# A change to a kernel

A Trainium2 kernel in raw Bass. Each change is traced through the code before it is run; then its result is given, and at the end why.

## The inputs

From the reference program:

~~~python
kernel_name = 'mk_gnn_resnorm_d4_gnn_r32_58aa83'
~~~

The reference program's inputs, by name, type and shape:

~~~text
x: float32 [3125, 128]
src: int32 [100000]
dst: int32 [100000]
edge_attr_9: float32 [100000, 9]
edge_weight: float32 [100000]
L0_gnn_gate_W: float32 [128, 128]
L0_gnn_gate_b: float32 [128]
L0_gnn_W1: float32 [128, 128]
L0_gnn_b1: float32 [128]
L0_gnn_W2: float32 [128, 128]
L0_gnn_b2: float32 [128]
L1_gnn_W: float32 [128, 128]
L1_gnn_b: float32 [128]
L2_gnn_W0: float32 [128, 256]
L2_gnn_b0: float32 [256]
L2_gnn_W1: float32 [256, 256]
L2_gnn_b1: float32 [256]
L2_gnn_W2: float32 [256, 256]
L2_gnn_b2: float32 [256]
L2_gnn_W3: float32 [256, 128]
L2_gnn_b3: float32 [128]
L3_gnn_w0: float32 [32, 1, 32]
L3_gnn_w1: float32 [32, 1, 32]
L3_gnn_w2: float32 [32, 1, 32]
L3_gnn_w3: float32 [32, 1, 32]
L3_gnn_w4: float32 [32, 1, 32]
~~~

## The kernel

This version passes the check below.

~~~python
from contextlib import ExitStack
import concourse.bass as bass
from concourse import mybir
F32 = mybir.dt.float32
BF16 = mybir.dt.bfloat16
F16 = mybir.dt.float16
I32 = mybir.dt.int32
U32 = mybir.dt.uint32
ALU = mybir.AluOpType
ACT = mybir.ActivationFunctionType
AX = mybir.AxisListType
RMAX = bass.bass_isa.ReduceOp.max
RADD = bass.bass_isa.ReduceOp.add
P = 128
D = 128
N = 3125
E = 100000
NB = -(-N // P)
LAST = N - (NB - 1) * P
CW = 512
NCH = -(-N // CW)
GT = 4
NG = -(-E // (P * GT))
NT = NG * GT
WIN = 24
SW = N + WIN + 3
NLOOP = NB
FAR = 8192
HB = 13
CODES = NB * WIN
EXACT = 256
NJ = 9
LN_EPS = 1e-5
NPARTS = 3
ROWW = NPARTS * D
NEIGHBORS = 10.0
class Counter:
    def __init__(self, sem):
        self.sem, self.value = sem, 0
class Engine:
    def __init__(self):
        self.steps = []
    def wait(self, *tokens):
        for token in tokens:
            if token is not None:
                self.steps.append(lambda e, t=token: e.wait_ge(t[0], t[1]))
    def run(self, fn, counter=None, by=1):
        if counter is None:
            self.steps.append(fn)
            return None
        counter.value += by
        self.steps.append(lambda e: fn(e).then_inc(counter.sem, by))
        return (counter.sem, counter.value)
    def chain(self, counter, *fns):
        token = None
        for fn in fns:
            self.wait(token)
            token = self.run(fn, counter)
        return token
    def emit(self, engine):
        self.flag = None
        for step in self.steps:
            step(engine)
def chunk_shape(c):
    if (c + 1) * CW <= N:
        return CW // P, P, CW
    assert N - c * CW == LAST
    return 1, LAST, LAST
def build_program(nc, a):
    with ExitStack() as ctx:
        def sb(name, shape, dt):
            return ctx.enter_context(nc.sbuf_tensor(name, shape, dt))
        def counter(name):
            return Counter(ctx.enter_context(nc.semaphore(name)))
        pe, dve, act, pool, sp = Engine(), Engine(), Engine(), Engine(), Engine()
        narrow_tab = [nc.dram_tensor(f"narrow_tab{i}", (N, ROWW), BF16, kind="Internal").ap() for i in range(2)]
        wide_tab = [nc.dram_tensor(f"wide_tab{i}", (N, 2 * ROWW), BF16, kind="Internal").ap() for i in range(2)]
        x_tab = [nc.dram_tensor(f"x_tab{i}", (N, D), F32, kind="Internal").ap() for i in range(3)]
        offset_tab = nc.dram_tensor("offset_tab", (P, NT), F32, kind="Internal").ap()
        S = sb("S", [P, NB, SW], BF16)
        U = sb("U", [P, NB * 2 * ROWW // 2], F32)
        agg_sb = sb("agg_sb", [P, 2, CW], F32)
        val = sb("val", [P, CW // P, D], F32)
        xres = sb("xres", [P, CW // P, D], F32)
        parts = sb("parts", [P, CW // P, NPARTS, D], BF16)
        w_sb = sb("w_sb", [P, 2, 2 * D], F32)
        bias_sb = sb("bias_sb", [P, 2 * D], F32)
        dinv = sb("dinv", [P, NB], F32)
        base_i = sb("base_i", [P, NG], I32)
        bn = sb("bn", [P, CW // P, 6], F32)
        mv = sb("mv", [P, CW // P, 2], F32)
        rstd = sb("rstd", [P, CW // P], F32)
        flag_f = sb("flag_f", [P, 8], F32)
        flag_i = sb("flag_i", [P, 1], I32)
        ones = sb("ones", [P, 1], BF16)
        one_f = sb("one_f", [P, 1], F32)
        deg_sb = sb("deg_sb", [P, NB], F32)
        def carve(region, at, shape, dt):
            size = 1
            for s in shape:
                size *= s
            words = -(-size * (2 if dt in (BF16, F16) else 4) // 4)
            view = region[:, at:at + words]
            if dt != F32:
                view = view.bitcast(dt)
            view = view[:, 0:size]
            if len(shape) == 2:
                view = view.rearrange("p (a b) -> p a b", a=shape[0])
            if len(shape) == 3:
                view = view.rearrange("p (a b c) -> p a b c", a=shape[0], b=shape[1])
            return view, at + words
        at = 0
        src_i, at = carve(U, at, [NT], I32)
        dst_i, at = carve(U, at, [NT], I32)
        code_f, at = carve(U, at, [NT], F32)
        lo_f, at = carve(U, at, [NT], F32)
        off_f, at = carve(U, at, [NT], F32)
        code_iota, at = carve(U, at, [CODES], F16)
        lo_iota, at = carve(U, at, [P], F16)
        base_f, at = carve(U, at, [NG], F32)
        group_min, at = carve(U, at, [NG], F32)
        ident, at = carve(U, at, [P], BF16)
        code_hot, at = carve(U, at, [2 * GT, CODES], BF16)
        lo_hot, at = carve(U, at, [2, GT, P], BF16)
        window, at = carve(U, at, [2, CODES], BF16)
        assert at <= U.shape[1], at
        U_bf = U[:, :].bitcast(BF16)
        NRING = 4
        at = 0
        acc, at = carve(U, at, [SW], F32)
        e_w, at = carve(U, at, [NT], F32)
        rows, at = carve(U, at, [NRING, GT, D], F32)
        gather_idx, at = carve(U, at, [NT], U32)
        e_off, at = carve(U, at, [NT], F32)
        win_iota, at = carve(U, at, [WIN], F32)
        hot, at = carve(U, at, [2, GT, WIN], F32)
        hot_w, at = carve(U, at, [2, GT, WIN], F32)
        k_at = U.shape[1] - NJ * D
        assert at <= k_at, at
        S_words = S[:, :, :].rearrange("p h d -> p (h d)").bitcast(F32)
        at = 0
        acc_j, at = carve(S_words, at, [NJ, SW], F32)
        attr, at = carve(S_words, at, [NT, NJ], F32)
        coef0, at = carve(S_words, at, [GT * NJ, WIN], F32)
        coef1, at = carve(S_words, at, [GT * NJ, WIN], F32)
        coef = [coef0, coef1]
        path_w, at = carve(S_words, at, [3, D // 4], F32)
        path_c, at = carve(S_words, at, [NJ, 4], F32)
        K_mat, at = carve(U, k_at, [NJ, D], F32)
        at = SW + NT
        g_src, at = carve(U, at, [NT + NLOOP], U32)
        g_dst_i, at = carve(U, at, [NT + NLOOP], I32)
        g_dst, at = carve(U, at, [NT + NLOOP], F32)
        g_iota, at = carve(U, at, [CW], F32)
        g_hot, at = carve(U, at, [CW], F32)
        g_zero, at = carve(U, at, [CW], BF16)
        g_rows, at = carve(U, at, [2 * ROWW], BF16)
        g_idx, at = carve(U, at, [1], U32)
        assert at <= k_at, at
        pa = ctx.enter_context(nc.psum_tensor("pa", [P, 4, 512], F32))
        pw = ctx.enter_context(nc.psum_tensor("pw", [P, 2, 512], F32))
        pd = ctx.enter_context(nc.psum_tensor("pd", [P, 512], F32))
        s_edges = counter("s_edges")
        s_const = counter("s_const")
        s_zero = counter("s_zero")
        s_prep = counter("s_prep")
        s_pred = counter("s_pred")
        s_code = counter("s_code")
        s_lo = counter("s_lo")
        s_win = counter("s_win")
        s_wcopy = counter("s_wcopy")
        s_wadd = counter("s_wadd")
        s_deg = counter("s_deg")
        s_sqrt = counter("s_sqrt")
        s_esrc = counter("s_esrc")
        s_off = counter("s_off")
        s_u = [counter(f"s_u{i}") for i in range(5)]
        s_w = counter("s_w")
        s_b = counter("s_b")
        s_agg = counter("s_agg")
        s_aggc = counter("s_aggc")
        s_out = counter("s_out")
        s_v = counter("s_v")
        s_a = counter("s_a")
        s_xl = counter("s_xl")
        s_xs = counter("s_xs")
        s_ps = counter("s_ps")
        s_eload = counter("s_eload")
        s_eload2 = counter("s_eload2")
        s_lane = counter("s_lane")
        s_kmat = counter("s_kmat")
        s_xt = [counter(f"s_xt{i}") for i in range(2)]
        s_accz = counter("s_accz")
        s_rows = [counter(f"s_rows{i}") for i in range(NRING)]
        s_hot = counter("s_hot")
        s_seg = counter("s_seg")
        s_accd = counter("s_accd")
        s_g_load = counter("s_g_load")
        s_g_vec = counter("s_g_vec")
        s_g_pool = counter("s_g_pool")
        s_g_col = counter("s_g_col")
        s_g_rows = counter("s_g_rows")
        s_g_mm = counter("s_g_mm")
        s_g_tick = counter("s_g_tick")
        s_g_done = counter("s_g_done")
        t_dst = sp.run(lambda e: e.dma_start(dst_i, a["dst"][:, 0:NT]), s_edges, 16)
        t_src = act.run(lambda e: e.dma_start(src_i, a["src"][:, 0:NT]), s_esrc, 16)
        def clear(engine, lo, hi):
            return engine.run(lambda e: e.memset(S[:, lo:hi, :].rearrange("p h d -> p (h d)").bitcast(F32), 0.0),
                              s_zero)
        pool.run(lambda e: e.iota(code_iota, pattern=[[1, CODES]], base=0, channel_multiplier=0,
                                  allow_small_or_imprecise_dtypes=True), s_const)
        pool.run(lambda e: e.iota(lo_iota, pattern=[[1, P]], base=0, channel_multiplier=0,
                                  allow_small_or_imprecise_dtypes=True), s_const)
        pool.run(lambda e: e.memset(ones[:, :], 1.0), s_const)
        pool.run(lambda e: e.memset(one_f[:, :], 1.0), s_const)
        t_id = pool.run(lambda e: e.memset(ident, 0.0), s_const)
        pool.wait(t_id)
        t_const = pool.run(lambda e: e.affine_select(out=ident, in_=ident, compare_op=ALU.not_equal, fill=1.0,
                                                     base=0, pattern=[[-1, P]], channel_multiplier=1), s_const)
        clear(pool, 0, 12)
        t_clear = clear(dve, 12, NB)
        dve.wait(t_dst)
        t = dve.run(lambda e: e.tensor_copy(off_f, dst_i), s_prep)
        dve.wait(t)
        t = dve.run(lambda e: e.tensor_reduce(group_min, off_f.rearrange("p (g t) -> p g t", t=GT), AX.X, ALU.min),
                    s_prep)
        dve.wait(t)
        t_gmin = dve.run(lambda e: e.tensor_scalar(group_min, group_min, -1.0, None, ALU.mult), s_prep)
        pool.wait(t_gmin)
        t_base = pool.run(lambda e: e.partition_all_reduce(base_f, group_min, P, RMAX), s_pred)
        dve.wait(t_src, t_gmin)
        t_hi = dve.run(lambda e: e.tensor_scalar(dst_i, src_i, 7, None, ALU.arith_shift_right), s_prep)
        dve.wait(t_hi)
        t_code = dve.run(lambda e: e.tensor_copy(code_f, dst_i), s_prep)
        t_lo = dve.run(lambda e: e.tensor_scalar(src_i, src_i, P - 1, None, ALU.bitwise_and), s_prep)
        dve.wait(t_lo)
        t_lof = dve.run(lambda e: e.tensor_copy(lo_f, src_i), s_prep)
        dve.wait(t_base)
        t = dve.run(lambda e: e.tensor_scalar(base_f, base_f, -1.0, None, ALU.mult), s_prep)
        dve.wait(t)
        t_basei = dve.run(lambda e: e.tensor_copy(base_i[:, :], base_f), s_prep)
        off_g = off_f.rearrange("p (g t) -> p g t", t=GT)
        dve.run(lambda e: e.tensor_tensor(off_g, off_g, base_f.unsqueeze(2).to_broadcast([P, NG, GT]), ALU.subtract),
                s_prep)
        beyond = lo_hot.rearrange("p a b c -> p (a b c)").bitcast(F32)[:, 0:NT // 2]
        for h in range(2):
            half = off_f[:, h * (NT // 2):(h + 1) * (NT // 2)]
            dve.wait((s_prep.sem, s_prep.value))
            dve.run(lambda e, half=half: e.tensor_scalar(beyond, half, float(WIN), float(FAR), ALU.is_ge, ALU.mult),
                    s_prep)
            dve.wait((s_prep.sem, s_prep.value))
            t_off = dve.run(lambda e, half=half: e.tensor_tensor(half, half, beyond, ALU.add), s_prep)
        dve.wait(t_off)
        t_codes = dve.run(lambda e: e.scalar_tensor_tensor(out=code_f, in0=code_f, scalar=float(WIN), in1=off_f,
                                                           op0=ALU.mult, op1=ALU.add), s_prep)
        sp.wait(t_off)
        t_offs = sp.run(lambda e: e.dma_start(offset_tab, off_f), s_off, 16)
        dve.wait(t_const, (s_zero.sem, s_zero.value))
        for h in range(NB):
            n = P if h < NB - 1 else LAST
            t_diag = dve.run(lambda e, h=h, n=n: e.tensor_copy(S[0:n, h, h * P:h * P + n], ident[0:n, 0:n]), s_zero)
        def one_hots(g):
            if g >= 2:
                dve.wait((s_win.sem, g - 1))
            for t in range(GT):
                col = slice(GT * g + t, GT * g + t + 1)
                dve.run(lambda e, t=t, col=col: e.tensor_scalar(lo_hot[:, g % 2, t], lo_iota, lo_f[:, col], None,
                                                                ALU.is_equal), s_lo)
                dve.run(lambda e, t=t, col=col: e.tensor_scalar(code_hot[:, (g % 2) * GT + t], code_iota,
                                                                code_f[:, col], None, ALU.is_equal), s_code)
        def add_window(g):
            pool.wait((s_wcopy.sem, g + 1))
            if g:
                pool.wait((s_wadd.sem, g))
            def step(e):
                first = e.value_load(base_i[0:1, g:g + 1], min_val=0, max_val=N - 1)
                place = S[:, :, bass.ds(first, WIN)]
                return e.tensor_tensor(place, place, window[:, g % 2].rearrange("p (h w) -> p h w", w=WIN), ALU.add)
            pool.run(step, s_wadd)
        dve.wait(t_codes)
        pool.wait(t_basei, t_diag)
        for g in range(NG):
            b = g % 2
            one_hots(g)
            pe.wait((s_lo.sem, GT * (g + 1)), (s_code.sem, GT * (g + 1)))
            if g >= 2:
                pe.wait((s_wcopy.sem, g - 1))
            for t in range(GT):
                for bank, (h0, h1) in enumerate(((0, HB), (HB, NB))):
                    last = t == GT - 1 and bank == 1
                    pe.run(lambda e, b=b, t=t, bank=bank, h0=h0, h1=h1: e.matmul(
                        pa[:, 2 * b + bank, 0:(h1 - h0) * WIN], lo_hot[:, b, t],
                        code_hot[:, b * GT + t, h0 * WIN:h1 * WIN], start=(t == 0), stop=(t == GT - 1)),
                        s_win if last else None)
            act.wait((s_win.sem, g + 1))
            if g >= 2:
                act.wait((s_wadd.sem, g - 1))
            act.run(lambda e, b=b: e.activation(window[:, b, 0:HB * WIN], pa[:, 2 * b, 0:HB * WIN], ACT.Copy))
            act.run(lambda e, b=b: e.activation(window[:, b, HB * WIN:CODES], pa[:, 2 * b + 1, 0:CODES - HB * WIN],
                                                ACT.Copy), s_wcopy)
            add_window(g)
        t_S = (s_wadd.sem, NG)
        pe.wait(t_S, t_const)
        for d in range(NB):
            m = P if d < NB - 1 else LAST
            for h in range(NB):
                k = P if h < NB - 1 else LAST
                last = d == NB - 1 and h == NB - 1
                pe.run(lambda e, d=d, m=m, h=h, k=k: e.matmul(pd[0:m, d:d + 1], S[0:k, h, d * P:d * P + m],
                                                              ones[0:k, :], start=(h == 0), stop=(h == NB - 1)),
                       s_deg if last else None)
        t_deg = (s_deg.sem, 1)
        dve.wait(t_codes)
        t = dve.run(lambda e: e.memset(deg_sb[:, :], 0.0), s_prep)
        dve.wait(t, t_deg)
        dve.run(lambda e: e.tensor_copy(deg_sb[:, 0:NB - 1], pd[:, 0:NB - 1]), s_prep)
        t = dve.run(lambda e: e.tensor_copy(deg_sb[0:LAST, NB - 1:NB], pd[0:LAST, NB - 1:NB]), s_prep)
        dve.wait(t)
        dve.run(lambda e: e.tensor_reduce(flag_f[:, 0:1], deg_sb[:, :], AX.X, ALU.max), s_prep)
        t = dve.run(lambda e: e.tensor_reduce(flag_f[:, 1:2], deg_sb[:, :], AX.X, ALU.add), s_prep)
        pool.wait(t)
        pool.run(lambda e: e.partition_all_reduce(flag_f[:, 2:3], flag_f[:, 0:1], P, RMAX), s_pred)
        t = pool.run(lambda e: e.partition_all_reduce(flag_f[:, 3:4], flag_f[:, 1:2], P, RADD), s_pred)
        dve.wait(t)
        dve.run(lambda e: e.tensor_scalar(flag_f[:, 4:5], flag_f[:, 2:3], float(EXACT), None, ALU.is_ge), s_prep)
        t = dve.run(lambda e: e.tensor_scalar(flag_f[:, 5:6], flag_f[:, 3:4], float(E + N), None, ALU.not_equal),
                    s_prep)
        dve.wait(t)
        t = dve.run(lambda e: e.tensor_tensor(flag_f[:, 6:7], flag_f[:, 4:5], flag_f[:, 5:6], ALU.max), s_prep)
        dve.wait(t)
        t_flag = dve.run(lambda e: e.tensor_copy(flag_i[:, :], flag_f[:, 6:7]), s_prep)
        engines = {"pe": pe, "dve": dve, "act": act, "pool": pool, "sp": sp}
        def load_flag(engine):
            engine.wait(t_flag)
            def step(e):
                engine.general = e.value_load(flag_i[0:1, 0:1], min_val=0, max_val=1)
            engine.run(step)
        for engine in (pe, dve, pool, sp):
            load_flag(engine)
        def begin(engine, general):
            def step(e):
                engine.guard = e.If(engine.general > 0) if general else e.If(engine.general < 1)
                engine.guard.__enter__()
            engine.run(step)
        def end(engine):
            def step(e):
                engine.guard.__exit__(None, None, None)
            engine.run(step)
        tiles_done = [0]
        general_bank = [None]
        def general_prepare(u_read):
            begin(sp, True)
            sp.wait(u_read)
            sp.run(lambda e: e.dma_start(g_src, a["src"].bitcast(U32)), s_g_load, 16)
            t = sp.run(lambda e: e.dma_start(g_dst_i, a["dst"]), s_g_load, 16)
            end(sp)
            begin(dve, True)
            dve.wait(u_read, t)
            dve.run(lambda e: e.tensor_copy(g_dst, g_dst_i), s_g_vec)
            end(dve)
            begin(pool, True)
            pool.wait(u_read)
            pool.run(lambda e: e.memset(g_zero, 0.0), s_g_pool)
            end(pool)
        def general_chunk(c, tiles, out, done, table=None, row_at=0, coef=None, ready=None):
            width = chunk_shape(c)[2]
            first = tiles_done[0]
            tiles_done[0] += tiles
            f32 = coef is not None
            hot = (g_hot if f32 else g_hot.bitcast(BF16))[:, 0:width]
            row_len = table.shape[1] if table is not None else 0
            row = (g_rows.bitcast(F32) if f32 else g_rows)[:, 0:row_len]
            t_prepared = (s_g_vec.sem, s_g_vec.value)
            t_before = (s_g_done.sem, s_g_done.value) if s_g_done.value else None
            begin(pool, True)
            pool.wait(t_before)
            if table is None:
                pool.run(lambda e: e.memset(g_rows, 1.0), s_g_pool)
            t_iota = pool.run(lambda e: e.iota(g_iota, pattern=[[1, CW]], base=c * CW, channel_multiplier=0,
                                               allow_small_or_imprecise_dtypes=True), s_g_pool)
            if table is not None:
                pool.wait(ready)
                def gather(e):
                    with e.Fori(0, tiles) as i:
                        e.wait_ge(s_g_col.sem, i * 2 + (2 * first + 1))
                        e.sem_inc(s_g_tick.sem, 1)
                        e.indirect_dma_start(row, None, table, bass.IndirectOffsetOnAxis(ap=g_idx, axis=0)) \
                            .then_inc(s_g_rows.sem, 16)
                pool.run(gather)
            end(pool)
            rows_first = s_g_rows.value
            if table is not None:
                s_g_rows.value += 16 * tiles
            def one_hots(e):
                with e.Fori(0, tiles) as i:
                    e.wait_ge(s_g_mm.sem, i + (first + 1))
                    e.tensor_copy(g_idx, g_src[:, bass.ds(i, 1)]).then_inc(s_g_col.sem, 1)
                    if f32:
                        ins = e.tensor_scalar(hot, g_iota[:, 0:width], g_dst[:, bass.ds(i, 1)],
                                              coef(i), ALU.is_equal, ALU.mult)
                    else:
                        ins = e.tensor_scalar(hot, g_iota[:, 0:width], g_dst[:, bass.ds(i, 1)], None, ALU.is_equal)
                    ins.then_inc(s_g_col.sem, 1)
            begin(dve, True)
            dve.wait(t_prepared, t_iota)
            dve.run(one_hots)
            end(dve)
            def products(e):
                if first == 0:
                    e.sem_inc(s_g_mm.sem, 1)
                e.matmul(out, g_zero[:, 0:P], g_zero[:, 0:width], start=True, stop=False, skip_group_check=True)
                with e.Fori(0, tiles) as i:
                    e.wait_ge(s_g_col.sem, i * 2 + (2 * first + 2))
                    if table is not None:
                        e.wait_ge(s_g_rows.sem, i * 16 + (rows_first + 16))
                    if f32:
                        ins = e.matmul(out, row, hot, start=False, stop=False, skip_group_check=True)
                    elif table is None:
                        ins = e.matmul(out, g_rows[:, 0:P], hot, start=False, stop=False, skip_group_check=True)
                    else:
                        for part in range(NPARTS):
                            at = row_at + part * D
                            ins = e.matmul(out, row[:, at:at + D], hot, start=False, stop=False,
                                           skip_group_check=True)
                    ins.then_inc(s_g_mm.sem, 1)
                ins = e.matmul(out, g_zero[:, 0:P], g_zero[:, 0:width], start=False, stop=True,
                               skip_group_check=True)
                ins.then_inc(s_g_done.sem, 1)
                if done is not None:
                    e.wait_ge(s_g_done.sem, t_done[1])
                    e.sem_inc(done.sem, 1)
            s_g_done.value += 1
            t_done = (s_g_done.sem, s_g_done.value)
            begin(pe, True)
            pe.wait(t_iota, general_bank[0])
            pe.run(products)
            end(pe)
            return t_done
        general_prepare(t_flag)
        for c in range(NCH):
            nq, m, width = chunk_shape(c)
            t = general_chunk(c, NT + NLOOP, pa[:, 0, 0:width], None)
            begin(dve, True)
            dve.wait(t)
            t = dve.run(lambda e, width=width: e.tensor_copy(g_hot[0:1, 0:width], pa[0:1, 0, 0:width]), s_g_vec)
            end(dve)
            begin(pe, True)
            pe.wait(t)
            for q in range(nq):
                t = pe.run(lambda e, q=q, m=m: e.matmul(pd[0:m, q:q + 1], g_hot[0:1, q * P:q * P + m],
                                                        one_f[0:1, :], start=True, stop=True),
                           s_g_done if q == nq - 1 else None)
            end(pe)
            begin(dve, True)
            dve.wait(t)
            general_bank[0] = dve.run(lambda e, nq=nq, m=m, c=c: e.tensor_copy(
                deg_sb[0:m, c * (CW // P):c * (CW // P) + nq], pd[0:m, 0:nq]), s_g_vec)
            end(dve)
        begin(dve, True)
        dve.wait(general_bank[0])
        end(dve)
        dve.wait(t_flag)
        t = dve.run(lambda e: e.tensor_scalar(dinv[:, :], deg_sb[:, :], 1.0, None, ALU.max), s_prep)
        act.wait(t)
        t = act.run(lambda e: e.activation(dinv[:, :], dinv[:, :], ACT.Sqrt), s_sqrt)
        dve.wait(t)
        t_dinv = dve.run(lambda e: e.reciprocal(dinv[:, :], dinv[:, :]), s_prep)
        def wait_v(value=None):
            return (s_v.sem, s_v.value)
        state = {
            "unit": 0,
            "out_read": [None, None],
            "agg_free": [None] * 4,
            "agg_sb_read": None,
            "w_read": None,
            "bias_read": None,
            "u_read": t_flag,
            "x_read": None,
            "val_stored": None,
            "parts_stored": None,
        }
        def load_weights(src, nin, nout, bias):
            sp.wait(state["w_read"])
            w = sp.run(lambda e: e.dma_start(w_sb[:, 0:nin, 0:nout * D], src), s_w, 16)
            sp.wait(state["bias_read"])
            b = None
            if bias is not None:
                b = sp.run(lambda e: e.dma_start(bias_sb[:, 0:nout * D], bias), s_b, 16)
            return w, b
        def load_residual(table, c):
            nq, rows_n, n = chunk_shape(c)
            sp.wait(state["x_read"])
            src = table[c * CW:c * CW + n, :].rearrange("(q p) d -> p q d", p=rows_n)
            return sp.run(lambda e: e.dma_start(xres[0:rows_n, 0:nq, :], src), s_xl, 16)
        def dinv_of(c):
            nq, rows_n, _ = chunk_shape(c)
            return dinv[0:rows_n, c * (CW // P):c * (CW // P) + nq].unsqueeze(2).to_broadcast([rows_n, nq, D])
        def split_and_store(c, buf, table, half):
            nq, r, n = chunk_shape(c)
            v = buf[0:r, 0:nq, :]
            part = [parts[0:r, 0:nq, i, :] for i in range(NPARTS)]
            act.wait(wait_v(), state["parts_stored"])
            t0 = act.run(lambda e: e.activation(part[0], v, ACT.Copy), s_a)
            dve.wait(t0)
            t1 = dve.run(lambda e: e.tensor_tensor(v, v, part[0], ALU.subtract), s_v)
            act.wait(t1)
            t2 = act.run(lambda e: e.activation(part[1], v, ACT.Copy), s_a)
            dve.wait(t2)
            t3 = dve.run(lambda e: e.tensor_tensor(part[2], v, part[1], ALU.subtract), s_v)
            sp.wait(t3)
            dest = table[c * CW:c * CW + n, half * ROWW:(half + 1) * ROWW].rearrange("(q p) w -> p q w", p=r)
            state["parts_stored"] = sp.run(
                lambda e: e.dma_start(dest, parts[0:r, 0:nq].rearrange("p q a d -> p q (a d)")), s_ps, 16)
        def layer_norm(c):
            nq, r, _ = chunk_shape(c)
            start = wait_v()
            dve.wait(start)
            for q in range(nq):
                t = dve.run(lambda e, q=q: e.bn_stats(bn[0:r, q, :], val[0:r, q, :]), s_v)
            dve.wait(t)
            for q in range(nq):
                t = dve.run(lambda e, q=q: e.bn_aggr(mv[0:r, q, :], bn[0:r, q, :]), s_v)
            dve.wait(t)
            t = dve.run(lambda e: e.tensor_scalar(rstd[0:r, 0:nq], mv[0:r, 0:nq, 1], LN_EPS, None, ALU.add), s_v)
            act.wait(t)
            t = act.run(lambda e: e.activation(rstd[0:r, 0:nq], rstd[0:r, 0:nq], ACT.Sqrt), s_a)
            dve.wait(t)
            t = dve.run(lambda e: e.reciprocal(rstd[0:r, 0:nq], rstd[0:r, 0:nq]), s_v)
            dve.wait(t)
            for q in range(nq):
                dve.run(lambda e, q=q: e.tensor_scalar(val[0:r, q, :], val[0:r, q, :], mv[0:r, q, 0:1],
                                                       rstd[0:r, q:q + 1], ALU.subtract, ALU.mult), s_v)
        def store_val(c, table):
            nq, r, n = chunk_shape(c)
            sp.wait(wait_v())
            dest = table[c * CW:c * CW + n, :].rearrange("(q p) d -> p q d", p=r)
            state["val_stored"] = sp.run(lambda e: e.dma_start(dest, val[0:r, 0:nq, :]), s_xs, 16)
        def product(c, lhs_of, rhs_of, nin, t_w, wait_for):
            nq, r, _ = chunk_shape(c)
            bank = state["unit"] % 2
            state["unit"] += 1
            pe.wait(t_w, wait_for, state["out_read"][bank])
            for q in range(nq):
                for i in range(nin):
                    last = q == nq - 1 and i == nin - 1
                    lhs, rhs = lhs_of(i, q, r), rhs_of(i)
                    t = pe.run(lambda e, q=q, i=i, lhs=lhs, rhs=rhs: e.matmul(
                        pw[0:r, bank, q * D:(q + 1) * D], lhs, rhs, start=(i == 0), stop=(i == nin - 1)),
                        s_out if last else None)
            return bank, t
        def dstep(fn, *tokens):
            dve.wait(wait_v() if s_v.value else None, *tokens)
            return dve.run(fn, s_v)
        def out_view(c, bank):
            nq, r, _ = chunk_shape(c)
            return pw[0:r, bank, 0:nq * D].rearrange("p (q d) -> p q d", d=D)
        def bias_of(c, half):
            nq, r, _ = chunk_shape(c)
            return bias_sb[0:r, half * D:(half + 1) * D].unsqueeze(1).to_broadcast([r, nq, D])
        def views(c):
            nq, r, _ = chunk_shape(c)
            return val[0:r, 0:nq, :], xres[0:r, 0:nq, :]
        def epilogue_conv(c, half, bank, t_out, t_b, table_out, relu, residual, x_out):
            v, x = views(c)
            out, dv = out_view(c, bank), dinv_of(c)
            state["out_read"][bank] = dstep(lambda e: e.tensor_tensor(v, out, dv, ALU.mult), t_out,
                                            state["val_stored"])
            state["bias_read"] = dstep(lambda e: e.tensor_tensor(v, v, bias_of(c, half), ALU.add), t_b)
            if residual is None:
                dstep(lambda e: e.scalar_tensor_tensor(out=v, in0=v, scalar=0.0, in1=dv, op0=ALU.max, op1=ALU.mult))
                split_and_store(c, val, table_out, half)
                return
            if relu:
                state["x_read"] = dstep(lambda e: e.scalar_tensor_tensor(out=v, in0=v, scalar=0.0, in1=x,
                                                                         op0=ALU.max, op1=ALU.add), residual)
            else:
                state["x_read"] = dstep(lambda e: e.tensor_tensor(v, v, x, ALU.add), residual)
            layer_norm(c)
            store_val(c, x_out)
        def load_parts(table, nhalf):
            view = U_bf[:, 0:NB * nhalf * ROWW].rearrange("p (h w) -> p h w", w=nhalf * ROWW)
            begin(sp, False)
            sp.wait(state["u_read"], state["parts_stored"])
            tokens = []
            per = NB // 5
            for i in range(5):
                full = per if i < 4 else per - 1
                h0 = i * per
                src = table[h0 * P:(h0 + full) * P, 0:nhalf * ROWW].rearrange("(h p) w -> p h w", p=P)
                t = sp.run(lambda e, src=src, h0=h0, full=full: e.dma_start(view[:, h0:h0 + full, :], src),
                           s_u[i], 16)
                if i == 4:
                    tail = table[(NB - 1) * P:N, 0:nhalf * ROWW]
                    t = sp.run(lambda e: e.dma_start(view[0:LAST, NB - 1, :], tail), s_u[i], 16)
                tokens.append(t)
            end(sp)
            return view, tokens, per
        def convolution(table_in, nin, nout, weights, bias, table_out=None, relu=False, x_in=None, x_out=None):
            t_w, t_b = load_weights(weights, nin, nout, bias)
            general_prepare(state["u_read"])
            view, t_parts, per = load_parts(table_in, nin)
            t_table = state["parts_stored"]
            t_x = [load_residual(x_in, 0) if x_in is not None else None]
            def aggregate(c, i):
                width = chunk_shape(c)[2]
                bank = 2 * (c % 2) + i
                pe.wait(state["agg_free"][bank])
                begin(pe, False)
                for h in range(NB):
                    k = P if h < NB - 1 else LAST
                    if h % per == 0 and c == 0 and i == 0:
                        pe.wait(t_parts[h // per])
                    for part in range(NPARTS):
                        at = i * ROWW + part * D
                        first, last = h == 0 and part == 0, h == NB - 1 and part == NPARTS - 1
                        t = pe.run(lambda e, h=h, k=k, at=at, first=first, last=last: e.matmul(
                            pa[:, bank, 0:width], view[0:k, h, at:at + D], S[0:k, h, c * CW:c * CW + width],
                            start=first, stop=last), s_agg if last else None)
                end(pe)
                general_bank[0] = None
                general_chunk(c, NT + NLOOP, pa[:, bank, 0:width], s_agg, table_in, row_at=i * ROWW, ready=t_table)
                return t
            def copy_sums(c, i, t_sums):
                width, bank = chunk_shape(c)[2], 2 * (c % 2) + i
                act.wait(t_sums, state["agg_sb_read"])
                t = act.run(lambda e: e.activation(agg_sb[:, i, 0:width], pa[:, bank, 0:width], ACT.Copy), s_aggc)
                state["agg_free"][bank] = t
                return t
            def finish(c, t_copied):
                for half in range(nout):
                    bank, t_out = product(c, lambda i, q, r: agg_sb[:, i, q * P:q * P + r],
                                          lambda i, half=half: w_sb[:, i, half * D:(half + 1) * D],
                                          nin, t_w, t_copied)
                    state["agg_sb_read"] = state["w_read"] = t_out
                    epilogue_conv(c, half, bank, t_out, t_b, table_out, relu, t_x[0], x_out)
                if x_in is not None and c + 1 < NCH:
                    t_x[0] = load_residual(x_in, c + 1)
            pending = None
            for c in range(NCH):
                t_sums = [aggregate(c, 0)]
                if pending is not None:
                    finish(*pending)
                if nin == 2:
                    t_sums.append(aggregate(c, 1))
                copied = [copy_sums(c, i, t) for i, t in enumerate(t_sums)]
                state["u_read"] = t_sums[-1]
                pending = (c, copied[-1])
            finish(*pending)
        def gate():
            t_w, t_b = load_weights(a["gate_w"], 1, 1, a["gate_b"])
            t_read = [None, None]
            def one_chunk(c):
                n = chunk_shape(c)[2]
                sp.wait(t_read[c % 2])
                t_xt = sp.run(lambda e, c=c, n=n: e.dma_start(agg_sb[:, c % 2, 0:n], a["x_t"][:, c * CW:c * CW + n]),
                              s_xt[c % 2], 16)
                t_x = load_residual(a["x"], c)
                bank, t_out = product(c, lambda i, q, r, c=c: agg_sb[:, c % 2, q * P:q * P + r],
                                      lambda i: w_sb[:, 0, 0:D], 1, t_w, t_xt)
                t_read[c % 2] = state["agg_sb_read"] = state["w_read"] = t_out
                v, x = views(c)
                out = out_view(c, bank)
                state["out_read"][bank] = state["bias_read"] = dstep(
                    lambda e, c=c: e.tensor_tensor(v, out, bias_of(c, 0), ALU.add), t_out, t_b)
                act.wait(wait_v())
                t = act.run(lambda e, v=v: e.activation(v, v, ACT.Sigmoid), s_a)
                state["x_read"] = dstep(lambda e, v=v, x=x: e.tensor_tensor(v, v, x, ALU.mult), t, t_x)
                dstep(lambda e, v=v, c=c: e.tensor_tensor(v, v, dinv_of(c), ALU.mult), t_dinv)
                split_and_store(c, val, narrow_tab[0], 0)
            for c in range(NCH):
                one_chunk(c)
        def gather_groups(table, t_table, coefs, accumulator, ncoef, t_acc, t_edge):
            rows_read = s_seg.value
            for engine in (pool, dve, pe):
                begin(engine, False)
            pool.wait(t_edge, t_table)
            dve.wait(t_edge, t_acc)
            width = ncoef * WIN
            def coefficients(g):
                b = g % 2
                if g >= 2:
                    dve.wait((s_seg.sem, rows_read + g - 1))
                off = e_off[:, GT * g:GT * (g + 1)].unsqueeze(2).to_broadcast([P, GT, WIN])
                lane = win_iota.unsqueeze(1).to_broadcast([P, GT, WIN])
                t = dve.run(lambda e: e.tensor_tensor(hot[:, b], off, lane, ALU.is_equal), s_hot)
                dve.wait(t)
                return dve.run(lambda e: coefs(e, g, b), s_hot)
            t_coef = coefficients(0)
            for g in range(NG):
                slot = g % NRING
                if g >= NRING:
                    pool.wait((s_seg.sem, rows_read + g - NRING + 1))
                for t in range(GT):
                    index = bass.IndirectOffsetOnAxis(ap=gather_idx[:, GT * g + t:GT * g + t + 1], axis=0)
                    t_rows = pool.run(lambda e, slot=slot, t=t, index=index: e.indirect_dma_start(
                        rows[:, slot, t], None, table, index), s_rows[slot], 16)
                pe.wait(t_coef, t_rows)
                if g >= 2:
                    pe.wait((s_accd.sem, acc_done[0] - 1))
                for t in range(GT):
                    rhs = hot_w[:, g % 2, t] if ncoef == 1 else coef[g % 2][:, t * NJ:(t + 1) * NJ, :]
                    t_seg = pe.run(lambda e, g=g, t=t, slot=slot, rhs=rhs: e.matmul(
                        pa[:, g % 2, 0:width], rows[:, slot, t], rhs, start=(t == 0), stop=(t == GT - 1)),
                        s_seg if t == GT - 1 else None)
                if g + 1 < NG:
                    t_coef = coefficients(g + 1)
                dve.wait(t_seg)
                if g:
                    dve.wait((s_accd.sem, s_accd.value))
                def add(e, g=g):
                    first = e.value_load(base_i[0:1, g:g + 1], min_val=0, max_val=N - 1)
                    if ncoef == 1:
                        place = accumulator[:, bass.ds(first, WIN)]
                        return e.tensor_tensor(place, place, pa[:, g % 2, 0:width], ALU.add)
                    place = accumulator[:, :, bass.ds(first, WIN)]
                    sums = pa[:, g % 2, 0:width].rearrange("p (j w) -> p j w", w=WIN)
                    return e.tensor_tensor(place, place, sums, ALU.add)
                t_added = dve.run(add, s_accd)
                acc_done[0] = s_accd.value
            for engine in (pool, dve, pe):
                end(engine)
            return t_added
        acc_done = [0]
        def load_edges(t_free):
            sp.wait(t_free, t_offs)
            begin(sp, False)
            sp.run(lambda e: e.dma_start(gather_idx, a["src"][:, 0:NT].bitcast(U32)), s_eload, 16)
            t = sp.run(lambda e: e.dma_start(e_off, offset_tab), s_eload, 16)
            end(sp)
            begin(pool, False)
            pool.wait(t_free)
            t_lane = pool.run(lambda e: e.iota(win_iota, pattern=[[1, WIN]], base=0, channel_multiplier=0,
                                               allow_small_or_imprecise_dtypes=True), s_lane)
            end(pool)
            return t, t_lane
        def weighted():
            t_table = state["val_stored"]
            t_free = state["u_read"]
            t_wt, t_b = load_weights(a["w_l1"], 1, 1, a["b_l1"])
            general_prepare(t_free)
            t_e, t_lane = load_edges(t_free)
            t_ew = sp.run(lambda e: e.dma_start(e_w, a["w"]), s_eload2, 16)
            dve.wait(t_free)
            t_acc = dve.run(lambda e: e.memset(acc, 0.0), s_accz)
            dve.wait(t_ew)
            begin(dve, False)
            dve.wait(t_lane)
            end(dve)
            def coefs(e, g, b):
                w = e_w[:, GT * g:GT * (g + 1)].unsqueeze(2).to_broadcast([P, GT, WIN])
                return e.tensor_tensor(hot_w[:, b], hot[:, b], w, ALU.mult)
            t_added = gather_groups(x_tab[0], t_table, coefs, acc, 1, t_acc, t_e)
            for c in range(NCH):
                width = chunk_shape(c)[2]
                t = general_chunk(c, NT, pa[:, 0, 0:width], None, x_tab[0],
                                  coef=lambda i: e_w[:, bass.ds(i, 1)], ready=t_table)
                begin(dve, True)
                dve.wait(t, t_acc)
                general_bank[0] = dve.run(lambda e, c=c, width=width: e.tensor_copy(
                    acc[:, c * CW:c * CW + width], pa[:, 0, 0:width]), s_g_vec)
                end(dve)
            begin(pe, False)
            pe.wait(t_added)
            end(pe)
            begin(pe, True)
            pe.wait(general_bank[0])
            end(pe)
            def one_chunk(c):
                t_x = load_residual(x_tab[0], c)
                bank, t_out = product(c, lambda i, q, r, c=c: acc[:, c * CW + q * P:c * CW + q * P + r],
                                      lambda i: w_sb[:, 0, 0:D], 1, t_wt, t_acc)
                state["w_read"] = state["u_read"] = t_out
                v, x = views(c)
                out = out_view(c, bank)
                state["out_read"][bank] = state["bias_read"] = dstep(
                    lambda e, v=v, out=out, c=c: e.tensor_tensor(v, out, bias_of(c, 0), ALU.add), t_out, t_b,
                    state["val_stored"])
                dstep(lambda e, v=v, x=x: e.tensor_tensor(v, v, x, ALU.add), t_x)
                layer_norm(c)
                store_val(c, x_tab[1])
                dstep(lambda e, v=v, x=x, c=c: e.tensor_tensor(x, v, dinv_of(c), ALU.mult))
                split_and_store(c, xres, narrow_tab[0], 0)
                state["x_read"] = wait_v()
            for c in range(NCH):
                one_chunk(c)
        def tensor_product():
            t_table = state["val_stored"]
            t_free = state["u_read"]
            general_prepare(t_free)
            t_e, t_lane = load_edges(t_free)
            sp.wait(t_free)
            sp.run(lambda e: e.dma_start(attr, a["attr"]), s_eload2, 16)
            sp.run(lambda e: e.dma_start(path_w, a["path_w"]), s_eload2, 16)
            t_attr = sp.run(lambda e: e.dma_start(path_c, a["path_c"]), s_eload2, 16)
            dve.wait(t_free)
            for j in range(NJ):
                t_acc = dve.run(lambda e, j=j: e.memset(acc_j[:, j], 0.0), s_accz)
            dve.wait(t_attr)
            for j in range(NJ):
                dve.run(lambda e, j=j: e.tensor_scalar(K_mat[:, j, 0:32], path_w[:, 0], path_c[:, j, 0:1], None,
                                                       ALU.mult), s_kmat)
                for k in range(3):
                    src = path_w[:, 1 if j < 4 else 2]
                    t_k = dve.run(lambda e, j=j, k=k, src=src: e.tensor_scalar(
                        K_mat[:, j, 32 + k:D:3], src, path_c[:, j, 1 + k:2 + k], None, ALU.mult), s_kmat)
            begin(dve, False)
            dve.wait(t_lane)
            end(dve)
            def coefs(e, g, b):
                h = hot[:, b].unsqueeze(2).to_broadcast([P, GT, NJ, WIN])
                at = attr[:, GT * g:GT * (g + 1), :].unsqueeze(3).to_broadcast([P, GT, NJ, WIN])
                return e.tensor_tensor(coef[b].rearrange("p (t j) w -> p t j w", t=GT), h, at, ALU.mult)
            t_added = gather_groups(x_tab[2], t_table, coefs, acc_j, NJ, t_acc, t_e)
            attr_flat = attr.rearrange("p t j -> p (t j)")
            for j in range(NJ):
                for c in range(NCH):
                    width = chunk_shape(c)[2]
                    t = general_chunk(c, NT, pa[:, 0, 0:width], None, x_tab[2],
                                      coef=lambda i, j=j: attr_flat[:, bass.ds(i * NJ + j, 1)], ready=t_table)
                    begin(dve, True)
                    dve.wait(t, t_acc)
                    general_bank[0] = dve.run(lambda e, c=c, j=j, width=width: e.tensor_copy(
                        acc_j[:, j, c * CW:c * CW + width], pa[:, 0, 0:width]), s_g_vec)
                    end(dve)
            begin(pe, False)
            pe.wait(t_added)
            end(pe)
            begin(pe, True)
            pe.wait(general_bank[0])
            end(pe)
            def one_chunk(c):
                t_x = load_residual(x_tab[2], c)
                bank, t_out = product(c, lambda j, q, r, c=c: acc_j[:, j, c * CW + q * P:c * CW + q * P + r],
                                      lambda j: K_mat[:, j, :], NJ, t_k, t_acc)
                v, x = views(c)
                out = out_view(c, bank)
                t = dstep(lambda e, v=v, out=out, x=x: e.scalar_tensor_tensor(
                    out=v, in0=out, scalar=NEIGHBORS ** -0.5, in1=x, op0=ALU.mult, op1=ALU.add), t_out, t_x,
                    state["val_stored"])
                state["out_read"][bank] = state["x_read"] = t
                layer_norm(c)
                store_val(c, a["out"])
            for c in range(NCH):
                one_chunk(c)
        gate()
        convolution(narrow_tab[0], 1, 1, a["w_l0_1"], a["b_l0_1"], table_out=narrow_tab[1])
        convolution(narrow_tab[1], 1, 1, a["w_l0_2"], a["b_l0_2"], x_in=a["x"], x_out=x_tab[0])
        weighted()
        convolution(narrow_tab[0], 1, 2, a["w_l2_0"], a["b_l2_0"], table_out=wide_tab[0])
        convolution(wide_tab[0], 2, 2, a["w_l2_1"], a["b_l2_1"], table_out=wide_tab[1])
        convolution(wide_tab[1], 2, 2, a["w_l2_2"], a["b_l2_2"], table_out=wide_tab[0])
        convolution(wide_tab[0], 2, 1, a["w_l2_3"], a["b_l2_3"], relu=True, x_in=x_tab[1], x_out=x_tab[2])
        tensor_product()
        sp.wait(state["val_stored"])
        block = ctx.enter_context(nc.Block())
        block.sync(sp.emit)
        block.scalar(act.emit)
        block.vector(dve.emit)
        block.gpsimd(pool.emit)
        block.tensor(pe.emit)
def coupling_constants():
    from fractions import Fraction
    from math import factorial
    import numpy as np
    def cg(j1, m1, j2, m2, j3, m3):
        if m3 != m1 + m2:
            return 0.0
        f = lambda n: factorial(round(n))
        c = ((2.0 * j3 + 1.0) * Fraction(
            f(j3 + j1 - j2) * f(j3 - j1 + j2) * f(j1 + j2 - j3) * f(j3 + m3) * f(j3 - m3),
            f(j1 + j2 + j3 + 1) * f(j1 - m1) * f(j1 + m1) * f(j2 - m2) * f(j2 + m2))) ** 0.5
        s = 0
        for v in range(max(-j1 + j2 + m3, -j1 + m1, 0), min(j2 + j3 + m1, j3 - j1 + j2, j3 + m3) + 1):
            s += (-1) ** (v + j2 + m2) * Fraction(f(j2 + j3 + m1 - v) * f(j1 - m1 + v),
                                                  f(v) * f(j3 - j1 + j2 - v) * f(j3 + m3 - v) * f(v + j1 - j2 - m3))
        return float(c * s)
    def real_to_complex(l):
        q = np.zeros((2 * l + 1, 2 * l + 1), dtype=np.complex128)
        for m in range(-l, 0):
            q[l + m, l + abs(m)] = 1 / np.sqrt(2)
            q[l + m, l - abs(m)] = -1j / np.sqrt(2)
        q[l, l] = 1
        for m in range(1, l + 1):
            q[l + m, l + abs(m)] = (-1) ** m / np.sqrt(2)
            q[l + m, l - abs(m)] = 1j * (-1) ** m / np.sqrt(2)
        return (-1j) ** l * q
    def wigner(l1, l2, l3):
        c = np.zeros((2 * l1 + 1, 2 * l2 + 1, 2 * l3 + 1))
        for m1 in range(-l1, l1 + 1):
            for m2 in range(-l2, l2 + 1):
                if abs(m1 + m2) <= l3:
                    c[l1 + m1, l2 + m2, l3 + m1 + m2] = cg(l1, m1, l2, m2, l3, m1 + m2)
        r = np.real(np.einsum("ij,kl,mn,ikn->jlm", real_to_complex(l1), real_to_complex(l2),
                              np.conj(real_to_complex(l3).T), c.astype(np.complex128)))
        return r / np.linalg.norm(r)
    mul = D // 4
    to_scalar, to_vector = (1 / (2 * mul)) ** 0.5, (3 / (3 * mul)) ** 0.5
    out = np.zeros((D, NJ, 4))
    comp = np.arange(3 * mul) % 3
    out[:mul, 0, 0] = wigner(0, 0, 0)[0, 0, 0] * to_scalar
    for k in range(3):
        for j in range(3):
            out[:mul, 1 + j, 1 + k] = wigner(0, 1, 1)[0, j, k] * to_vector
        out[mul:, 0, 1 + k] = wigner(1, 0, 1)[comp, 0, k] * to_vector
        out[mul:, 1 + k, 0] = wigner(1, 1, 0)[comp, k, 0] * to_scalar
        for j in range(5):
            out[mul:, 4 + j, 1 + k] = wigner(1, 2, 1)[comp, j, k] * to_vector
    return out.astype(np.float32)
def kernel(**inputs):
    import numpy as np
    import concourse.bacc as bacc
    from concourse.bass_utils import run_bass_kernel_spmd
    v = {k: np.asarray(x) for k, x in inputs.items()}
    src = np.zeros(NT * P, v["src"].dtype)
    dst = np.full(NT * P, FAR, v["dst"].dtype)
    src[:E], dst[:E] = v["src"], v["dst"]
    loop_src = np.zeros(NLOOP * P, v["src"].dtype)
    loop_dst = np.full(NLOOP * P, FAR, v["dst"].dtype)
    loop_src[:N] = loop_dst[:N] = np.arange(N)
    tiles = lambda x: np.ascontiguousarray(x.reshape(-1, P).T)
    w = np.zeros(NT * P, v["edge_weight"].dtype)
    w[:E] = v["edge_weight"]
    attr = np.zeros((NT * P, NJ), v["edge_attr_9"].dtype)
    attr[:E] = v["edge_attr_9"]
    row = lambda b: np.ascontiguousarray(np.broadcast_to(b, (P, b.shape[-1])))
    wide = lambda m: np.ascontiguousarray(m.reshape(-1, P, m.shape[-1]).transpose(1, 0, 2))
    mats = [v[f"L3_gnn_w{i}"][:, 0, :] for i in range(5)]
    stack = lambda s, m: np.concatenate([mats[s], np.repeat(mats[m], 3, axis=0)], axis=0)
    arrays = {
        "x": v["x"], "x_t": np.ascontiguousarray(v["x"].T),
        "src": tiles(np.concatenate([src, loop_src])), "dst": tiles(np.concatenate([dst, loop_dst])),
        "w": tiles(w), "attr": np.ascontiguousarray(attr.reshape(NT, P, NJ).transpose(1, 0, 2)),
        "gate_w": wide(v["L0_gnn_gate_W"]), "gate_b": row(v["L0_gnn_gate_b"]),
        "w_l0_1": wide(v["L0_gnn_W1"]), "b_l0_1": row(v["L0_gnn_b1"]),
        "w_l0_2": wide(v["L0_gnn_W2"]), "b_l0_2": row(v["L0_gnn_b2"]),
        "w_l1": wide(v["L1_gnn_W"].T), "b_l1": row(v["L1_gnn_b"]),
        **{f"w_l2_{i}": wide(v[f"L2_gnn_W{i}"]) for i in range(4)},
        **{f"b_l2_{i}": row(v[f"L2_gnn_b{i}"]) for i in range(4)},
        "path_w": np.ascontiguousarray(np.stack([stack(0, 3), stack(1, 2), stack(1, 4)], axis=1)),
        "path_c": coupling_constants(),
    }
    nc = bacc.Bacc("TRN2", target_bir_lowering=False, num_devices=1)
    args = {k: nc.dram_tensor(f"in_{k}", x.shape, mybir.dt.from_np(x.dtype), kind="ExternalInput").ap()
            for k, x in arrays.items()}
    args["out"] = nc.dram_tensor("out", (N, D), F32, kind="ExternalOutput").ap()
    build_program(nc, args)
    r = run_bass_kernel_spmd(nc, [{f"in_{k}": x for k, x in arrays.items()}], core_ids=[0])
    return r.results[0]["out"]
~~~

## The check

Each version is built for the chip and then run in the instruction-level simulator with its race detector on. The run must end, and the outputs must be finite and agree with the reference within bounds. A version can fail by a data race, a semaphore race, a deadlock, NaN or inf, wrong values, a read of memory that it has not written, or a refusal by the build. The simulator fills memory that was never written with NaN and refuses most reads of bytes that still belong to an earlier tile.

## Change 1, to the kernel above

~~~diff
--- before.py
+++ after.py
@@ -324,7 +324,7 @@
         t = pool.run(lambda e: e.partition_all_reduce(flag_f[:, 3:4], flag_f[:, 1:2], P, RADD), s_pred)
         dve.wait(t)
         dve.run(lambda e: e.tensor_scalar(flag_f[:, 4:5], flag_f[:, 2:3], float(EXACT), None, ALU.is_ge), s_prep)
-        t = dve.run(lambda e: e.tensor_scalar(flag_f[:, 5:6], flag_f[:, 3:4], float(E + N), None, ALU.not_equal),
+        t = dve.run(lambda e: e.tensor_scalar(flag_f[:, 5:6], flag_f[:, 3:4], float(E + N), None, ALU.is_equal),
                     s_prep)
         dve.wait(t)
         t = dve.run(lambda e: e.tensor_tensor(flag_f[:, 6:7], flag_f[:, 4:5], flag_f[:, 5:6], ALU.max), s_prep)
~~~

### Trace

1. The diff has one hunk. It alters the compare in `flag_f[:, 5:6]` from `ALU.not_equal` to `ALU.is_equal` against `float(E + N)`. It touches `flag_f`, then `flag_i`, and so the runtime branch of every `begin(engine, general)`. No shape, bank or semaphore is renamed.

2. Legality: `is_equal` with an immediate on a [P, 1] fp32 column is already used for `lo_hot`. E + N = 103125 is below 2^24, so the fp32 compare is exact.

3. What does the flag become? `flag_f[:, 3:4]` is the sum of all degrees counted from S. The fast path drops edges whose offset is at least WIN, so a sum of 103125 means that the windows held every edge. Previously that gave 0, and the fast bodies ran. Now it gives 1, `max` keeps 1, and `e.If(engine.general > 0)` is taken on PE, DVE, Pool and SP. If edges had been dropped, the new flag would be 0 and the sums would be wrong. The drawn edges are not printed, but for E sorted edges at a mean degree of 32, 512 edges span about 16 nodes, within WIN = 24. The likely flag is 1.

4. Is the general path complete in arithmetic? NG = 196, NT = 784, NLOOP = 25, so a degree chunk runs 809 tiles and NCH = 7. Padding has dst 8192, which never equals `g_iota`. Loop tiles add the N self edges. Degree values and the convolution sums follow the same definition, so values close.

5. Tile handshake. Trip 0: PE does `sem_inc(s_g_mm.sem, 1)`, DVE waits for 1, writes `g_idx` and `hot`, and `s_g_col` reaches 2; PE waits for 2 and its matmul makes `s_g_mm` 2. Trip 400 waits for `s_g_mm` 401 and `s_g_col` 802. Trip 808 waits for 809 and 1618. With a table, Pool waits for `i * 2 + (2 * first + 1)`, and PE also waits for 16 per gather. DVE rewrites `g_idx` and `hot` only after the previous matmul. No cycle appears.

6. Overlay in U: g_ data begin at SW + NT = 3152 + 784 = 3936 words; `off_f` covers 3136 to 3920, so the `offset_tab` transfer is clear of them. Earlier readers of the overlay finished before `t_flag`, which these four engines wait on.

7. Is `general_prepare` ordered against earlier users each time? First call: `general_prepare(t_flag)`, fine. Second call: in the first `convolution`, `general_prepare(state["u_read"])`. The state holds `"u_read": t_flag`, and `gate()` never updates it. So the second call also waits only for `t_flag`, which was met long before.

8. SP side of that second call: SP first works through the gate's stores, which wait for DVE steps that follow the degree loops, so `g_src` and `g_dst_i` are rewritten after DVE has read them. That closes. DVE waits for `general_bank[0]` after its degree loops, so its own earlier reads of `g_dst` are complete.

9. Pool side: the gate gives Pool no work. After chunk 6's `t_iota` step, Pool leaves one If, enters the next, waits for `t_flag`, and runs `e.memset(g_zero, 0.0)`. Meanwhile PE for degree chunk 6 does `pe.wait(t_iota, general_bank[0])`, then `e.matmul(out, g_zero[:, 0:P], g_zero[:, 0:width], start=True, ...)`, and after 809 tiles reads `g_zero` again for `stop=True`. Pool's only wait on PE there is `t_before`, chunk 5's completion. Nothing orders the memset with either read. The next Pool wait on `s_g_done`, in the convolution's first chunk, comes after the memset.

10. The Trainium skill's architecture page says that engines are independent and unsynchronised access to one memory is a hazard. The bytes written are again zero, so values would survive, but a write against a read without an order is a race. With flag 0 both sides were skipped, so the original never exposed it.

11. Later prepares: `u_read` becomes `t_sums[-1]`, whose `s_agg` increment follows a wait on `s_g_done`, or the last `t_out` in `weighted`. Those order `g_zero` and `g_src`. About 112,000 tiles in all also make the run very long, a possible timeout, but the race lies in the first 5,663.

12. Forecast: the changed flag very likely sends the run into the general branches, and Pool's second memset of `g_zero` is unordered with PE's reads in the last degree chunk. That is met before any output exists. Wrong values (if the sum differs) and a timeout rank below it. A data race is expected.

Verdict before the run: it fails with a data race (chance of passing: 9 in 100).

### Result

The version failed with a data race.

~~~text
RaceCondition: Single-core race (core 0)
READ(U) without proper synchronization with prior op WRITE(U) which is Pool instruction #237, but this READ is only synchronized with Pool instructions through #236.
Prior Instruction I-21744 :  PL Memset wait:S[s_prep]>=24 out=[dt.bfloat16@U_set+14774:[[19200, 128], [1, 512]]] mode=Const constant=0  update:S[s_g_pool]++1
Current Instruction I-32936 :  PE Matmult wait:S[s_g_vec]>=13 out=[dt.float32@pa_set:[[2048, 128], [1, 53]]] in=[dt.bfloat16@U_set+14774:[[19200, 128], [1, 53]], dt.bfloat16@U_set+14774:[[19200, 128], [1, 128]]] start_tensor_calc=True stop_tensor_calc=False tile_size=(128, 128) tile_position=(0, 0) 
~~~

## Why change 1 failed

Another version passed the same check. Against the failing version:

~~~diff
--- before.py
+++ after.py
@@ -324,7 +324,7 @@
         t = pool.run(lambda e: e.partition_all_reduce(flag_f[:, 3:4], flag_f[:, 1:2], P, RADD), s_pred)
         dve.wait(t)
         dve.run(lambda e: e.tensor_scalar(flag_f[:, 4:5], flag_f[:, 2:3], float(EXACT), None, ALU.is_ge), s_prep)
-        t = dve.run(lambda e: e.tensor_scalar(flag_f[:, 5:6], flag_f[:, 3:4], float(E + N), None, ALU.is_equal),
+        t = dve.run(lambda e: e.tensor_scalar(flag_f[:, 5:6], flag_f[:, 3:4], float(E + N), None, ALU.not_equal),
                     s_prep)
         dve.wait(t)
         t = dve.run(lambda e: e.tensor_tensor(flag_f[:, 6:7], flag_f[:, 4:5], flag_f[:, 5:6], ALU.max), s_prep)
@@ -475,7 +475,7 @@
             "agg_sb_read": None,
             "w_read": None,
             "bias_read": None,
-            "u_read": t_flag,
+            "u_read": t_dinv,
             "x_read": None,
             "val_stored": None,
             "parts_stored": None,
@@ -860,20 +860,18 @@
         block.gpsimd(pool.emit)
         block.tensor(pe.emit)
 def coupling_constants():
-    from fractions import Fraction
     from math import factorial
     import numpy as np
     def cg(j1, m1, j2, m2, j3, m3):
         if m3 != m1 + m2:
             return 0.0
         f = lambda n: factorial(round(n))
-        c = ((2.0 * j3 + 1.0) * Fraction(
-            f(j3 + j1 - j2) * f(j3 - j1 + j2) * f(j1 + j2 - j3) * f(j3 + m3) * f(j3 - m3),
-            f(j1 + j2 + j3 + 1) * f(j1 - m1) * f(j1 + m1) * f(j2 - m2) * f(j2 + m2))) ** 0.5
+        c = ((2.0 * j3 + 1.0) * f(j3 + j1 - j2) * f(j3 - j1 + j2) * f(j1 + j2 - j3) * f(j3 + m3) * f(j3 - m3)
+             / (f(j1 + j2 + j3 + 1) * f(j1 - m1) * f(j1 + m1) * f(j2 - m2) * f(j2 + m2))) ** 0.5
         s = 0
         for v in range(max(-j1 + j2 + m3, -j1 + m1, 0), min(j2 + j3 + m1, j3 - j1 + j2, j3 + m3) + 1):
-            s += (-1) ** (v + j2 + m2) * Fraction(f(j2 + j3 + m1 - v) * f(j1 - m1 + v),
-                                                  f(v) * f(j3 - j1 + j2 - v) * f(j3 + m3 - v) * f(v + j1 - j2 - m3))
+            s += ((-1) ** (v + j2 + m2) * f(j2 + j3 + m1 - v) * f(j1 - m1 + v)
+                  / (f(v) * f(j3 - j1 + j2 - v) * f(j3 + m3 - v) * f(v + j1 - j2 - m3)))
         return float(c * s)
     def real_to_complex(l):
         q = np.zeros((2 * l + 1, 2 * l + 1), dtype=np.complex128)
~~~

Change 1 makes `flag_f[:, 5:6]` equal 1 when the window sum is `E + N`, so `e.If(engine.general > 0)` bodies run. In the first convolution, `general_prepare(state["u_read"])` still holds `t_flag`, the 24th `s_prep` increment. After chunk 6's iota, Pool has no other wait before `e.memset(g_zero, 0.0)`. PE's chunk 6, 53 columns wide, waits for `t_iota` and for `general_bank[0]`, which is `s_g_vec` 13. Neither is ordered with that later memset, which matches the message: synchronized through Pool #236, the write is #237. Offset 14774 is `g_zero`.

Hunk 1 restores `not_equal`, so these inputs skip both sides. Hunk 2 sets `"u_read": t_dinv`. That DVE step comes after the last `deg_sb` copy, itself after PE's last read of `g_zero`, so the order holds in the general branch too: a cure, though that branch is not run there. In the first passing kernel flag 0 alone protected the same lines.

The deciding rule, two engines touching one buffer without an ordering wait, comes from the message and the Trainium skill's architecture page. By the code both memsets write zeros and nothing writes `g_zero` between them, so this race should leave a chip's values intact; the checker objects.

On a chip. Only the checker objects to this; by the code and the pages no harm to the result on a chip follows (not run).

The trace in hindsight. The forecast was right. Step 9 decided it, naming the second memset of `g_zero` against the matmuls of degree chunk 6; the message names the `start=True` one. Step 2 gives a false precedent: the `is_equal` for `lo_hot` compares the row `lo_iota` with the [P, 1] operand `lo_f[:, col]`, not a column with an immediate. Its verdict of legality held, since the run got past the build. Step 3 rested on a guess, since the drawn edges and their order are not printed; the result settles that the flag is 1, because a general matmul ran. Step 11's long run, recounted at 111,510 tiles, stays untested: the race stopped the run, and the passing version skips those tiles when its flag is 0. Step 3's wrong values for edges outside the windows are not run either; restoring `not_equal` removes that inversion.

To carry over. When a change flips the condition that selects a runtime branch, check the waits inside the branch that now runs. Look in particular at a buffer that a later stage initialises again behind a token that was met before its earlier readers started.
